# A change to a kernel

A Trainium2 kernel in raw Bass. Each change is traced through the code before it is run; then its result is given, and at the end why.

## The inputs

From the reference program:

~~~python
kernel_name = 'mk_adaln_ffn_d2_seqx_r8_6ee376'
~~~

The reference program's inputs, by name, type and shape:

~~~text
x: float32 [32, 128, 128]
fside_BxS_0: float32 [32, 128]
cond_1024: float32 [32, 128]
L0_cond_coeffs: float32 [3, 3, 3]
L0_ffn_Wg: float32 [128, 8]
L0_ffn_bg: float32 [8]
L0_ffn_W1: float32 [8, 128, 256]
L0_ffn_b1: float32 [8, 256]
L0_ffn_W2: float32 [8, 256, 128]
L0_ffn_b2: float32 [8, 128]
L1_cond_Wx: float32 [128, 128]
L1_cond_Wh: float32 [128, 128]
L1_cond_b: float32 [128]
L1_ffn_ln_scale: float32 [128]
L1_ffn_ln_bias: float32 [128]
L1_ffn_gate_w: float32 [8, 128]
L1_ffn_Wg: float32 [8, 128, 256]
L1_ffn_Wu: float32 [8, 128, 256]
L1_ffn_Wd: float32 [8, 256, 128]
L1_ffn_sWg: float32 [128, 256]
L1_ffn_sWu: float32 [128, 256]
L1_ffn_sWd: float32 [256, 128]
~~~

## The kernel

This version passes the check below. Parts that the changes do not touch are left out, as marked.

~~~python
from contextlib import ExitStack
import concourse.bass as bass
from concourse import mybir
ALU = mybir.AluOpType
ACT = mybir.ActivationFunctionType
F32 = mybir.dt.float32
F32R = mybir.dt.float32r
I32 = mybir.dt.int32
U32 = mybir.dt.uint32
AX_X = mybir.AxisListType.X
P = 128
B, T, D = 32, 128, 128
E, HID, TOPK = 8, 256, 2
NC = HID // P
STEPS = 16
BLK = STEPS * B
TOK = T * B
NB = TOK // BLK
NT = BLK // P
U0 = E * NC
W1 = NB * NC
LAG = 4
RING = 4
TEMP = 5.0
EPS0, EPS1, LN_EPS = 1e-9, 1e-5, 1e-5
NEG = -3.0e38
ROW_GATE, ROW_B1, ROW_LNS, ROW_LNB, ROW_CB, ROW_H0 = 0, 8, 24, 25, 26, 32
G_HI, G_LO, G_HI2 = 0, 32, 64
REGION = TOK + P
ROW = D + 2
SLOTS = TOPK * TOK // P + E
PAD_ROWS = E * REGION
PAD_DEST = 1.0e6
ROWS_RING, OUT_RING = 8, 4
UNROLL = 8
assert UNROLL == ROWS_RING
TABLE_LEAD = 2
ROWS_AT_COL = TABLE_LEAD + SLOTS
PADS_AT_COL = ROWS_AT_COL + SLOTS
CONSTS = {}
for _name, _size in (("ident", P), ("tri", P), ("ones", P), ("center", P), ("ramp", E), ("region", E), ("ids", NT * TOPK),
                     ("dest", SLOTS), ("full", TOK // P), ("upto", E * E), ("slot", SLOTS), ("mean", 1), ("power", NT), ("pad", ROW)):
    CONSTS[_name] = slice(sum(s.stop - s.start for s in CONSTS.values()),
                          sum(s.stop - s.start for s in CONSTS.values()) + _size)
CONST_COLS = CONSTS["pad"].stop
XT_AT, LOGIT_AT, GT_AT = 0, 8, 14
P_AT = {1: 2, 3: 1, 5: 0}
S_AT = {13: 2, 14: 1, 15: 0}
CENTER_AT, LOGIT1_AT, ROWS_AT, RANK_AT = 5, 8, 13, 0
LOGITS_IN, LOGITS_DONE, FIRST_CHOICE, SECOND_CHOICE, EXPS, GATES, META = 8, 9, 10, 10, 11, 12, 13
XP_AT = 5
HEAD = U0 - XP_AT
SCATTER_AT = 3
SPLIT_AT = 6
XP_AT = 5
HEAD = U0 - XP_AT
SCATTER_AT = 3
TAIL_STEPS = {0: tuple((NB - 2, s) for s in (11, 12, 13, 14)), 1: ((NB - 2, 15), None, None, None), 2: (None, None, (NB - 1, 0), (NB - 1, 1)),
              6: ((NB - 1, 14), (NB - 1, 15), None, None)}
for _w in range(3, 6):
    TAIL_STEPS[_w] = tuple((NB - 1, 4 * (_w - 3) + _k) for _k in (2, 3, 4, 5))
NO_STEPS = (None,) * 4
TAIL_XP = 2
TAIL_CENTER = {2: NB - 2, 7: NB - 1}
TAIL_LOGIT = {3: NB - 2, 8: NB - 1}
TAIL_ROWS = {4: NB - 2, 9: NB - 1}
TAIL_RANK = {1: NB - 3, 6: NB - 2, 11: NB - 1}
TAIL_COUNTS = 14
LOOP_LINKS = 28
def a_use(n):
    return 1 + 6 * n
def b_use(n):
    return 1 + 4 * n
def step_col(s):
    return (s % 4) * P + (s // 4) * B
def has(i, first):
    return not isinstance(i, int) or i >= first
class Chain:
    def __init__(self, eng, sem):
        self.eng, self.sem, self.base, self.n = eng, sem, 0, 0
    def __call__(self, ins):
        self.n += 1
        ins.then_inc(self.sem, 1)
        self.eng.wait_ge(self.sem, self.base + self.n)
    def at(self, base):
        self.base, self.n = base, 0
def constant_tables():
    import numpy as np
    p, c = np.arange(P)[:, None], np.zeros((P, CONST_COLS), np.float32)
    c[:, CONSTS["ident"]] = np.eye(P)
    c[:, CONSTS["tri"]] = p < np.arange(P)
    c[:, CONSTS["ones"]] = 1.0
    c[:, CONSTS["center"]] = np.eye(P) - 1.0 / D
    c[:, CONSTS["ramp"]] = E - np.arange(E)
    c[:, CONSTS["region"]] = REGION * np.arange(E)
    k = np.arange(NT * TOPK)
    c[:, CONSTS["ids"]] = p * NT + k // TOPK + (k % TOPK) * TOK
    c[:, CONSTS["dest"]] = TOPK * TOK + P * np.arange(SLOTS) + p
    c[:, CONSTS["full"]] = P * np.arange(TOK // P)
    c[:, CONSTS["upto"]] = np.tril(np.ones((E, E))).reshape(-1)
    c[:, CONSTS["slot"]] = np.arange(SLOTS)
    c[:, CONSTS["mean"]] = 1.0 / D
    c[:, CONSTS["power"]] = -0.5
    c[:, CONSTS["pad"].stop - 1] = PAD_DEST
    return c
def build(nc, consts, x, fside_BxS_0, cond_1024, L0_cond_coeffs, L0_ffn_Wg, L0_ffn_bg, L0_ffn_W1, L0_ffn_b1,
          L0_ffn_W2, L0_ffn_b2, L1_cond_Wx, L1_cond_Wh, L1_cond_b, L1_ffn_ln_scale, L1_ffn_ln_bias,
          L1_ffn_gate_w, L1_ffn_Wg, L1_ffn_Wu, L1_ffn_Wd, L1_ffn_sWg, L1_ffn_sWu, L1_ffn_sWd, out):
    regions = nc.dram_tensor("regions", (PAD_ROWS + P, ROW), F32, kind="Internal").ap()
    results = nc.dram_tensor("results", (TOPK * TOK + SLOTS * P, D), F32, kind="Internal").ap()
    with ExitStack() as ctx:
        def sb(name, shape, dt=F32):
            return ctx.enter_context(nc.sbuf_tensor(name, shape, dt))
        def sem(name):
            return ctx.enter_context(nc.semaphore(name))
        banks = ctx.enter_context(nc.psum_tensor("banks", [P, 8, BLK], F32))
        hidden, acc = banks[:, 0:2, :], banks[:, 2:4, :]
        gate_ps, bank_a, rnn_ps, bank_b = (banks[:, n, :] for n in (4, 5, 6, 7))
        pair_ps = ((banks[:, 0, :], banks[:, 1, :]), (gate_ps, bank_a))
        up_ps, result_ps = hidden, acc
        turned_ps, act_turned_ps = (gate_ps, bank_a), (rnn_ps, bank_b)
        split_w = sb("split_w", [P, 4 * U0 * P], F32R)
        w1_hi, w1_lo, w2_hi, w2_lo = (split_w[:, k * U0 * P:(k + 1) * U0 * P] for k in range(4))
        wgu_hi, wgu_lo = split_w[:, 0:2 * U0 * P], split_w[:, 2 * U0 * P:4 * U0 * P]
        wgu, wd = sb("wgu", [P, E * 2 * HID]), sb("wd", [P, E * HID])
        sw_raw = sb("sw_raw", [P, 3 * HID])
        sw_hi, sw_lo = sb("sw_hi", [P, 2 * HID], F32R), sb("sw_lo", [P, 2 * HID], F32R)
        wx, wh = sb("wx", [P, P]), sb("wh", [P, P])
        wgate0, gate_b0 = sb("wgate0", [P, E]), sb("gate_b0", [P, E])
        gate_b1, wgate1 = sb("gate_b1", [P, E]), sb("wgate1", [P, E])
        b2_raw, b2_hi, b2s = sb("b2_raw", [P, P]), sb("b2_hi", [P, P]), sb("b2s", [P, P], F32R)
        prow, pcol = sb("prow", [P, P]), sb("pcol", [P, P])
        const_sb = sb("const_sb", [P, CONST_COLS])
        const = {k: const_sb[:, s] for k, s in CONSTS.items()}
        ident = const["ident"]
        lnb_tile, sel = sb("lnb_tile", [P, P]), sb("sel", [P, E, P], F32R)
        coef, xpow = sb("coef", [96, 9]), sb("xpow", [96, D])
        ypow, scond = sb("ypow", [96, 2, T]), sb("scond", [96, 3, T])
        delta, sfac = sb("delta", [96, B]), sb("sfac", [96, 3, BLK])
        prep = sb("prep", [P, 3 * BLK])
        xin, zt, z = (prep[:, k * BLK:(k + 1) * BLK] for k in range(3))
        xT = sb("xT", [P, NB * BLK])
        hT = sb("hT", [P, (NB + 1) * BLK])
        base = sb("base", [P, NB, BLK])
        in_hi, in_lo = sb("in_hi", [P, 2 * BLK], F32R), sb("in_lo", [P, 2 * BLK], F32R)
        gT = sb("gT", [P, 2 * BLK], F32R)
        gates3 = sb("gates3", [P, NT, P])
        gate_sb = sb("gate_sb", [P, 2, BLK])
        actv, gated = sb("actv", [P, RING, BLK]), sb("gated", [P, RING, BLK])
        h_hi, h_lo = sb("h_hi", [P, RING, BLK], F32R), sb("h_lo", [P, RING, BLK], F32R)
        hc, hc2 = sb("hc", [P, BLK]), sb("hc2", [P, BLK])
        rt = {k: sb("rt_" + k, [P, 2 * NT, E]) for k in
              ("logit", "d", "score", "one1", "d2", "two", "mask", "th", "num", "den", "e", "g", "gate")}
        rs = {k: sb("rs_" + k, [P, 2 * NT]) for k in ("m1", "s1", "m2", "s2", "sum", "top", "den", "inv")}
        first, second, both = slice(0, NT), slice(NT, 2 * NT), slice(0, 2 * NT)
        var, rstd = sb("var", [P, NT]), sb("rstd", [P, NT])
        rank, picks = sb("rank", [P, NT, E]), [sb(f"pick{k}", [P, NT, E]) for k in range(TOPK)]
        choices, new_choices = sb("choices", [P, E]), sb("new_choices", [P, E])
        ids, pos_f = sb("ids", [P, NT, TOPK]), sb("pos_f", [P, NT, TOPK])
        hrow_last = prep[:, 0:NT * TOPK * ROW].rearrange("p (t k c) -> p t k c", t=NT, k=TOPK)
        hrows = [sb("hrow", [P, NT, TOPK, ROW]), hrow_last]
        poss = [sb(f"pos{k}", [P, NT, TOPK], U32) for k in range(2)]
        counts, ends, blocks = sb("counts", [P, E]), sb("ends", [P, E]), sb("blocks", [P, E])
        table = sb("table", [P, PADS_AT_COL + E], I32)
        def carve(buf, *shapes):
            at = 0
            for shape in shapes:
                size = shape[0] * shape[1]
                yield buf[:, at:at + size].rearrange("p (a b) -> p a b", a=shape[0])
                at += size
        filled, upto_v, passed, per_slot = carve(xT, (E, TOK // P), (E, E), (SLOTS, E), (3, SLOTS))
        slot_e, slot_row, starts = (per_slot[:, k, :] for k in range(3))
        rows, silu_row, act_row, act_col, y_row = carve(hT, (ROWS_RING, ROW), (2, HID), (2, HID), (2, HID), (OUT_RING, D))
        state_hi, state_lo = (w.rearrange("p (a b) -> p a b", a=2) for w in (in_hi[:, 0:2 * P], in_lo[:, 0:2 * P]))
        y_dest = sb("y_dest", [P, OUT_RING], U32)
        parts = split_w.bitcast(F32).rearrange("p (n k t) -> p n k t", n=NB, k=TOPK)
        state_tile = sw_raw[:, 0:BLK]
        w1_raw, w2_raw = (base.rearrange("p n t -> p (n t)")[:, k * U0 * P:(k + 1) * U0 * P] for k in range(2))
        (consts_in, params_in, cond_in, w1_in, w2_in, wgu_in, wd_in, shared_in, small_in, rnn_w_in, x_in, pads_done,
         scattered, y_out) = [
            sem(s) for s in ("consts_in", "params_in", "cond_in", "w1_in", "w2_in", "wgu_in", "wd_in", "shared_in",
                             "small_in", "rnn_w_in", "x_in", "pads_done", "scattered", "y_out")]
# ... lines 183 to 185 left out
        (a_ready, a_free, b_ready, b_free, hid_ready, gate_ready, gate_copied, down_done, acc_taken, rnn_ready, h_done) = [
            sem(s) for s in ("a_ready", "a_free", "b_ready", "b_free", "hid_ready", "gate_ready", "gate_copied",
                             "down_done", "acc_taken", "rnn_ready", "h_done")]
        (gelu_done, gated_done, hi_act, hi_dve, lo_done, z_split, d_ready, th_ready, gates_ready) = [
            sem(s) for s in ("gelu_done", "gated_done", "hi_act", "hi_dve", "lo_done", "z_split", "d_ready", "th_ready",
                             "gates_ready")]
        (var_ready, rstd_ready, chosen_ready, pos_ready, table_ready) = [
            sem(s) for s in ("var_ready", "rstd_ready", "chosen_ready", "pos_ready", "table_ready")]
        (q_cast, q_split, pair_ready, silu_done, prod_done, down1_done, base_done, wgu_cast, wgu_split, high_ready) = [
            sem(s) for s in ("q_cast", "q_split", "pair_ready", "silu_done", "prod_done", "down1_done", "base_done",
                             "wgu_cast", "wgu_split", "high_ready")]
        (turned, state_ready, up_ready, slot_silu, slot_prod, act_turned, act_copied, result_ready, y_ready, summed) = [
            sem(s) for s in ("turned", "state_ready", "up_ready", "slot_silu", "slot_prod", "act_turned", "act_copied",
                             "result_ready", "y_ready", "summed")]
        rows_in = [sem(f"rows_in{s}") for s in range(ROWS_RING)]
        results_out = [sem(f"results_out{s}") for s in range(OUT_RING)]
        parts_in = [sem(f"parts_in{n}") for n in range(NB)]
        dve_chain, scatter_go = sem("dve_chain"), sem("scatter_go")
        def cols(n):
            return bass.ds(n * BLK, BLK)
        def hcols(n, off=0, size=BLK):
            return bass.ds((n + 1) * BLK + off, size)
        def slot(n):
            return bass.ds((n % 2) * BLK, BLK)
        def acc_of(n):
            return acc.rearrange("p a n -> p (a n)")[:, slot(n)]
        def table_values(eng, at, count, most):
            return nc.values_load_multi_w_load_instructions(
                table[0:1, bass.ds(at, count)], engines=[eng.engine], min_val=0, max_val=most,
                skip_runtime_bounds_check_because="the vector engine clamped the table's values")[1]
        def wait_high(eng, i, u):
            eng.wait_ge(hi_dve if u % 2 else hi_act, U0 // 2 * i + u // 2 + 1)
        def layers_of(i, last):
            return not last, has(i, 2)
        def own(n):
            return 1 if isinstance(n, int) and n == NB - 1 else 0
        def shared(w, part, c):
            return w[:, part * HID + c * P:part * HID + (c + 1) * P]
        x_rows = x.rearrange("b (n q r) d -> n q b (r d)", n=NB, q=4)
        y_rows = out.rearrange("b (n q r) d -> n q b (r d)", n=NB, q=4)
        result_rows = results[0:TOPK * TOK, :].rearrange("(k n p r) d -> k n p (r d)", k=TOPK, n=NB, r=NT)
        block = ctx.enter_context(nc.Block())
        @block.sync
        def _(sp):
            def load_x(n):
                for q in range(4):
                    src = x_rows[n, q] if isinstance(n, int) else x_rows[bass.ds(n, 1), q].squeeze(0)
                    sp.dma_start(xin[q * B:(q + 1) * B, :], src).then_inc(x_in, 16)
            def load_rows(it, reused):
                first_rows = table_values(sp, ROWS_AT_COL + it * UNROLL, UNROLL, PAD_ROWS)
                for s, row in enumerate(first_rows):
                    if reused:
                        sp.wait_ge(y_ready, (it - 1) * UNROLL + s + 1)
                    sp.dma_start(rows[:, s, :], regions[bass.ds(row, P), :]).then_inc(rows_in[s], 16)
            sp.dma_start(const_sb[:, :], consts).then_inc(consts_in, 16)
            load_x(0)
            sp.wait_ge(cleared, 2)
            sp.dma_start(prow[ROW_H0:ROW_H0 + B, :], cond_1024).then_inc(params_in, 16)
            sp.dma_start(prow[ROW_B1:ROW_B1 + U0, :], L0_ffn_b1.rearrange("e (c h) -> (e c) h", c=NC)).then_inc(params_in, 16)
            sp.dma_start(prow[ROW_GATE:ROW_GATE + E, :], L1_ffn_gate_w).then_inc(params_in, 16)
            for row, v in ((ROW_LNS, L1_ffn_ln_scale), (ROW_LNB, L1_ffn_ln_bias), (ROW_CB, L1_cond_b)):
                sp.dma_start(prow[row:row + 1, :], v.rearrange("(o d) -> o d", o=1)).then_inc(params_in, 16)
            sp.dma_start(wgate0[:, :], L0_ffn_Wg).then_inc(small_in, 16)
            sp.dma_start(gate_b0[:, :], L0_ffn_bg.rearrange("(o e) -> o e", o=1).partition_broadcast(P).squeeze(1)).then_inc(small_in, 16)
            for row in (G_HI, G_LO, G_HI2):
                sp.dma_start(b2_raw[row:row + E, :], L0_ffn_b2).then_inc(small_in, 16)
            sp.dma_start(wx[:, :], L1_cond_Wx).then_inc(rnn_w_in, 16)
            sp.dma_start(wh[:, :], L1_cond_Wh).then_inc(rnn_w_in, 16)
            sp.wait_ge(a_ready, a_use(0) + 1)
            load_x(1)
            sp.dma_start(sw_raw[:, 0:HID], L1_ffn_sWg).then_inc(shared_in, 16)
            sp.dma_start(sw_raw[:, HID:2 * HID], L1_ffn_sWu).then_inc(shared_in, 16)
            sp.dma_start(sw_raw[:, 2 * HID:].rearrange("p (c d) -> p c d", c=NC), L1_ffn_sWd.rearrange("(c h) d -> h c d", c=NC)).then_inc(shared_in, 16)
            wgu_v = wgu.rearrange("p (e g h) -> p e g h", e=E, g=2)
            sp.dma_start(wgu_v[:, :, 0, :], L1_ffn_Wg.rearrange("e d h -> d e h")).then_inc(wgu_in, 16)
            sp.dma_start(wgu_v[:, :, 1, :], L1_ffn_Wu.rearrange("e d h -> d e h")).then_inc(wgu_in, 16)
            for c in range(NC):
                sp.dma_start(wd.rearrange("p (e c d) -> p e c d", c=NC, d=D)[:, :, c, :],
                             L1_ffn_Wd[:, c * P:(c + 1) * P, :].rearrange("e h d -> h e d")).then_inc(wd_in, 16)
            sp.wait_ge(consts_in, 16)
            sp.dma_start(regions[PAD_ROWS:PAD_ROWS + P, :], const["pad"]).then_inc(pads_done, 16)
            with sp.Fori(2, NB) as n:
                sp.wait_ge(a_ready, a_use(n - 1) + 1)
                load_x(n)
            sp.wait_ge(table_ready, 1)
            for row in table_values(sp, PADS_AT_COL, E, PAD_ROWS - P):
                sp.dma_start(regions[bass.ds(row, P), :], const["pad"]).then_inc(pads_done, 16)
            sp.wait_ge(scattered, 16 * NB * NT * TOPK)
            sp.wait_ge(pads_done, 16 * (E + 1))
            load_rows(0, False)
            with sp.Fori(1, SLOTS // UNROLL) as it:
                load_rows(it, True)
            for landed in results_out:
                sp.wait_ge(landed, 16 * SLOTS // OUT_RING)
            for n in range(NB):
                sp.dma_start(parts[:, n, :, :], result_rows[:, n].rearrange("k p c -> p k c")).then_inc(parts_in[n], 16)
            sp.wait_ge(y_out, NB * 4 * 16)
        @block.gpsimd
        def _(pool):
            pool.memset(prow[:, :], 0.0).then_inc(cleared, 1)
            pool.memset(b2_raw[:, :], 0.0).then_inc(cleared, 1)
            pool.memset(gates3[:, :, :], 0.0).then_inc(cleared, 1)
            pool.wait_ge(consts_in, 16)
            def inv_std(n):
                pool.wait_ge(var_ready, n + 1)
                pool.tensor_tensor(rstd[:, :], var[:, :], const["power"], ALU.pow).then_inc(rstd_ready, 1)
            def scatter(n, t, k):
                if t == 0 and k == 0:
                    pool.wait_ge(b_free, b_use(n) + 3)
                    pool.wait_ge(pos_ready, n + 1)
                    pool.sem_inc(scatter_go, 1)
                pool.indirect_dma_start(regions, bass.IndirectOffsetOnAxis(ap=poss[own(n)][:, t, k:k + 1], axis=0),
                                        hrows[own(n)][:, t, k, :], None).then_inc(scattered, 16)
            def low0(i, u):
                k = U0 * i + u
                wait_high(pool, i, u)
                if has(k, RING):
                    pool.wait_ge(down_done, k + 1 - RING)
                pool.tensor_tensor(h_lo[:, u % RING, :], gated[:, u % RING, :],
                                   h_hi[:, u % RING, :].bitcast(F32), ALU.subtract).then_inc(lo_done, 1)
            def body0(i):
                for u in range(U0):
                    low0(i, u)
                    if has(i, 2) and u == LOGITS_IN - 1:
                        inv_std(i - 2)
                    if has(i, 3) and SCATTER_AT <= u < SCATTER_AT + NT * TOPK:
                        scatter(i - 3, *divmod(u - SCATTER_AT, TOPK))
            def scatter_block(n):
                for t in range(NT):
                    if t == NT // 2 and n + 1 < NB:
                        inv_std(n + 1)
                    for k in range(TOPK):
                        scatter(n, t, k)
            for c in range(NC):
                half = slice(c * E * P, (c + 1) * E * P)
                pool.wait_ge(w2_cast, c + 1)
                pool.tensor_tensor(w2_lo[:, half], w2_raw[:, half], w2_hi[:, half].bitcast(F32),
                                   ALU.subtract).then_inc(w2_split, 1)
            for i in range(3):
                body0(i)
            with pool.Fori(3, NB - 1) as i:
                body0(i)
            body0(NB - 1)
            for n in range(NB - 3, NB):
                scatter_block(n)
            def scatter_result(j, s):
                pool.wait_ge(y_ready, j + 1)
                pool.sem_inc(scatter_go, 1)
                pool.indirect_dma_start(results, bass.IndirectOffsetOnAxis(ap=y_dest[:, s:s + 1], axis=0),
                                        y_row[:, s, :], None).then_inc(results_out[s], 16)
            with pool.Fori(0, SLOTS // UNROLL) as it:
                for s in range(UNROLL):
                    scatter_result(it * UNROLL + s, s % OUT_RING)
        @block.scalar
        def _(act):
            for g in range(3):
                part = slice(32 * g, 32 * g + 32)
                act.dma_start(coef[part, :], L0_cond_coeffs[g].rearrange("b c -> (b c)").partition_broadcast(32)).then_inc(cond_in, 16)
                act.dma_start(ypow[part, 0, :], cond_1024).then_inc(cond_in, 16)
                if g:
                    act.dma_start(xpow[part, :], fside_BxS_0).then_inc(cond_in, 16)
            for e0 in (0, E // 2):
                act.dma_start(w1_raw.rearrange("p (e h) -> p e h", e=E)[:, e0:e0 + E // 2, :],
                              L0_ffn_W1[e0:e0 + E // 2].rearrange("e d h -> d e h")).then_inc(w1_in, 16)
            for c in range(NC):
                act.dma_start(w2_raw.rearrange("p (e c d) -> p e c d", c=NC, d=D)[:, :, c, :],
                              L0_ffn_W2[:, c * P:(c + 1) * P, :].rearrange("e h d -> h e d")).then_inc(w2_in, 16)
            def copy_a(use, dst, size=BLK):
                act.wait_ge(a_ready, use + 1)
                nc.scalar.copy(dst, bank_a[:, 0:size]).then_inc(a_free, 1)
            def gelu(i, u):
                k = U0 * i + u
                act.wait_ge(hid_ready, k + 1)
                if has(k, RING):
                    act.wait_ge(gated_done, k + 1 - RING)
                nc.scalar.activation(actv[:, u % RING, :], hidden[:, u % 2, :], ACT.Gelu,
                                     bias=pcol[:, ROW_B1 + u:ROW_B1 + u + 1]).then_inc(gelu_done, 1)
            def copy_gate(i, e):
                g = E * i + e
                act.wait_ge(gate_ready, g + 1)
                if has(g, 2):
                    act.wait_ge(gated_done, U0 * i + NC * (e - 1))
                nc.scalar.copy(gate_sb[:, e % 2, :], gate_ps[:, :]).then_inc(gate_copied, 1)
            def tanh_step(n, s):
                act.wait_ge(rnn_ready, STEPS * n + s + 1)
                nc.scalar.activation(hT[:, hcols(n, step_col(s), B)], rnn_ps[:, step_col(s):step_col(s) + B],
                                     ACT.Tanh, bias=pcol[:, ROW_CB:ROW_CB + 1]).then_inc(h_done, 1)
            def router_tanh(r, layers):
                act.wait_ge(d_ready, r + 1)
                for layer in layers:
                    part, temp = (first, TEMP) if layer == 0 else (second, 1.0)
                    ins = nc.scalar.activation(rt["th"][:, part, :], rt["d"][:, part, :], ACT.Tanh, scale=0.5 / temp)
                ins.then_inc(th_ready, 1)
            def round0(i, u):
                k = U0 * i + u
                act.wait_ge(gated_done, k + 1)
                if has(k, RING):
                    act.wait_ge(down_done, k + 1 - RING)
                nc.scalar.copy(h_hi[:, u % RING, :], gated[:, u % RING, :]).then_inc(hi_act, 1)
            def centered(n):
                act.wait_ge(b_ready, b_use(n) + 1)
                nc.scalar.copy(state_tile, hT[:, hcols(n)])
                nc.scalar.copy(hc[:, :], bank_b[:, :])
                nc.scalar.activation(hc2[:, :], bank_b[:, :], ACT.Square).then_inc(b_free, 1)
            def copy_rows(n):
                act.wait_ge(b_ready, b_use(n) + 3)
                if own(n) == 0 and has(n, 1):
                    act.wait_ge(scattered, 16 * NT * TOPK * n)
                src = bank_b.rearrange("p (t d) -> p t d", t=NT)
                nc.scalar.copy(hrows[own(n)][:, :, 0, 0:D], src)
                nc.scalar.copy(hrows[own(n)][:, :, 1, 0:D], src).then_inc(b_free, 1)
            def cast_state(n):
                act.wait_ge(h_done, STEPS * (n + 1) + 1)
                if n < 2:
                    act.wait_ge(hid_ready, U0 * (NB - 1 + n))
                else:
                    act.wait_ge(pair_ready, NC * (n - 1))
                nc.scalar.copy(in_hi[:, slot(n)], hT[:, hcols(n)]).then_inc(q_cast, 1)
            def body0(i, last=False):
                for u in range(U0):
                    gelu(i, u)
                    if not last and u == GT_AT + 1:
                        if has(i, 1):
                            act.wait_ge(down_done, U0 * i)
                        copy_a(a_use(i + 1) + 5, gT[:, slot(i + 1)])
                    if u % NC == 0:
                        copy_gate(i, u // NC)
                    else:
                        round0(i, u - 1)
                    if not last and u == XT_AT:
                        copy_a(a_use(i + 1), xT[:, cols(i + 1)])
                    if u == FIRST_CHOICE:
                        router_tanh(i + 1, [k for k in range(2) if layers_of(i, last)[k]])
                    if has(i, 2):
                        if u < XP_AT:
                            tanh_step(i - 2, HEAD + u)
                        if u == CENTER_AT:
                            centered(i - 2)
                    if has(i, 1) and u >= XP_AT:
                        tanh_step(i - 1, u - XP_AT)
                    if has(i, 2) and u == ROWS_AT + 1:
                        copy_rows(i - 2)
                    if isinstance(i, int) and i == 0 and u == SPLIT_AT:
                        act.wait_ge(shared_in, 48)
                        nc.scalar.copy(sw_hi[:, :], sw_raw[:, 0:2 * HID]).then_inc(shared_cast, 1)
                    if last and u == SPLIT_AT:
                        cast_state(0)
            def cast_wgu(e):
                act.wait_ge(wgu_in, 32)
                act.wait_ge(hid_ready, U0 * NB)
                cols_e = slice(e * 2 * HID, (e + 1) * 2 * HID)
                nc.scalar.copy(wgu_hi[:, cols_e], wgu[:, cols_e]).then_inc(wgu_cast, 1)
            def silu(w):
                act.wait_ge(pair_ready, w + 1)
                if w < RING:
                    act.wait_ge(gated_done, U0 * (NB - 1) + U0 - RING + w + 1)
                else:
                    act.wait_ge(prod_done, w + 1 - RING)
                nc.scalar.activation(actv[:, w % RING, :], pair_ps[w % 2][0], ACT.Silu).then_inc(silu_done, 1)
            def copy_base(n):
                act.wait_ge(down1_done, NC * (n + 1))
                nc.scalar.copy(base[:, n, :], acc_of(n)).then_inc(base_done, 1)
            def tail():
                for w in range(W1):
                    steps = [step for step in TAIL_STEPS.get(w, NO_STEPS) if step]
                    for step in steps[0:1]:
                        tanh_step(*step)
                    silu(w)
                    for step in steps[1:]:
                        tanh_step(*step)
                    if w % NC == 0 and w // NC + 1 < NB:
                        cast_state(w // NC + 1)
                    if w in TAIL_CENTER:
                        centered(TAIL_CENTER[w])
                    if w - 1 in TAIL_ROWS:
                        copy_rows(TAIL_ROWS[w - 1])
                    if w - 1 in TAIL_LOGIT:
                        router_tanh(TAIL_LOGIT[w - 1] + 3, [1])
                    if w % NC == 0 and w >= 2 * NC:
                        copy_base(w // NC - 2)
                    if w >= W1 - E:
                        cast_wgu(w - (W1 - E))
                copy_base(NB - 2)
                copy_base(NB - 1)
            def round_turned(j, s, first):
                act.wait_ge(turned, j + 1)
                if not (first and s < 2):
                    act.wait_ge(up_ready, j - 1)
                nc.scalar.copy(state_hi[:, s % 2, :], turned_ps[s % 2][:, 0:P]).then_inc(high_ready, 1)
            def slot_silu_of(j, s, first):
                act.wait_ge(up_ready, j + 1)
                if not (first and s < 2):
                    act.wait_ge(slot_prod, j - 1)
                nc.scalar.activation(silu_row[:, s % 2, :], up_ps[:, s % 2, 0:HID], ACT.Silu).then_inc(slot_silu, 1)
            def copy_act(j, s, first):
                act.wait_ge(act_turned, j + 1)
                if not (first and s < 2):
                    act.wait_ge(result_ready, j - 1)
                nc.scalar.copy(act_col[:, s % 2, :], act_turned_ps[s % 2][:, 0:HID]).then_inc(act_copied, 1)
            def slots(it, first=False, last=False):
                for s in range(UNROLL):
                    j = it * UNROLL + s
                    slot_silu_of(j, s, first)
                    if not (last and s >= UNROLL - 2):
                        round_turned(j + 2, s + 2, first)
                    if not (first and s == 0):
                        copy_act(j - 1, s - 1, first)
            copy_a(0, pcol[:, :], P)
            copy_a(a_use(0), xT[:, cols(0)])
            for h in range(2):
                act.wait_ge(w1_in, 32)
                for e in range(E // 2 * h, E // 2 * (h + 1)):
                    nc.scalar.copy(w1_hi[:, e * HID:(e + 1) * HID], w1_raw[:, e * HID:(e + 1) * HID]).then_inc(w1_cast, 1)
            act.wait_ge(w2_in, 32)
            for c in range(NC):
                half = slice(c * E * P, (c + 1) * E * P)
                nc.scalar.copy(w2_hi[:, half], w2_raw[:, half]).then_inc(w2_cast, 1)
            router_tanh(0, [0])
            copy_a(a_use(0) + 5, gT[:, slot(0)])
            for i in range(3):
                body0(i)
            with act.Fori(3, NB - 1) as i:
                body0(i)
            body0(NB - 1, last=True)
            tail()
            round_turned(0, 0, True)
            round_turned(1, 1, True)
            slots(0, first=True)
            with act.Fori(1, SLOTS // UNROLL - 1) as it:
                slots(it)
            slots(SLOTS // UNROLL - 1, last=True)
            copy_act(SLOTS - 1, UNROLL - 1, False)
            for n in range(NB):
                act.wait_ge(summed, n + 1)
                for q in range(4):
                    act.dma_start(y_rows[n, q], base[q * B:(q + 1) * B, n, :]).then_inc(y_out, 16)
        @block.vector
        def _(dve):
            link = Chain(dve, dve_chain)
            def per_tile(v, part=both):
                return v[:, part].unsqueeze(2).to_broadcast([P, part.stop - part.start, E])
            def per_expert(v, part=first):
                return v[:, :].unsqueeze(1).to_broadcast([P, part.stop - part.start, E])
            def factor(n, c):
                if has(n, 1):
                    dve.wait_ge(a_ready, a_use(n - 1) + 4 - c)
                src = scond[:, c, bass.ds(n * STEPS, STEPS)].rearrange("p (q r) -> p r q", q=4)
                dve.tensor_tensor(
                    sfac[:, c, :].rearrange("p (r q b) -> p r q b", r=4, q=4),
                    src.unsqueeze(3).to_broadcast([96, 4, 4, B]),
                    delta[:, :].unsqueeze(1).unsqueeze(1).to_broadcast([96, 4, 4, B]),
                    ALU.mult).then_inc(sfac_ready, 1)
# ... lines 538 to 555 left out
            def logits0(n):
                use = a_use(n) + 4
                dve.wait_ge(a_ready, use + 1)
                dve.tensor_tensor(rt["logit"][:, first, :], bank_a[:, 0:NT * E].rearrange("p (t e) -> p t e", e=E),
                                  per_expert(gate_b0), ALU.add).then_inc(a_free, 1)
            def variance1(n):
                dve.wait_ge(b_ready, b_use(n) + 2)
                dve.tensor_scalar(var[:, :], bank_b[:, NT * E:NT * E + NT], LN_EPS, None, ALU.add).then_inc(var_ready, 1)
            def logits1(n):
                use = b_use(n) + 1
                dve.wait_ge(rstd_ready, n + 1)
                dve.tensor_tensor(rt["logit"][:, second, :], bank_b[:, 0:NT * E].rearrange("p (t e) -> p t e", e=E),
                                  per_tile(rstd, first), ALU.mult).then_inc(b_free, 1)
                dve.wait_ge(b_free, use + 1)
                link(dve.tensor_tensor(rt["logit"][:, second, :], rt["logit"][:, second, :], per_expert(gate_b1), ALU.add))
            def less_maximum(r, part):
                link(dve.tensor_reduce(rs["m1"][:, part], rt["logit"][:, part, :], AX_X, ALU.max))
                dve.tensor_tensor(rt["d"][:, part, :], rt["logit"][:, part, :], per_tile(rs["m1"], part), ALU.subtract).then_inc(d_ready, 1)
            def first_choice(r, part):
                d, score, one1, d2 = (rt[k][:, part, :] for k in ("d", "score", "one1", "d2"))
                ramp = per_expert(const["ramp"], part)
                dve.wait_ge(d_ready, r + 1)
                link(dve.scalar_tensor_tensor(out=score, in0=d, scalar=0.0, in1=ramp, op0=ALU.is_ge, op1=ALU.mult))
                link(dve.tensor_reduce(rs["s1"][:, part], score, AX_X, ALU.max))
                link(dve.tensor_tensor(one1, score, per_tile(rs["s1"], part), ALU.is_equal))
                link(dve.scalar_tensor_tensor(out=d2, in0=one1, scalar=NEG, in1=d, op0=ALU.mult, op1=ALU.add))
                link(dve.tensor_reduce(rs["m2"][:, part], d2, AX_X, ALU.max))
            def second_choice(part):
                score, d2, two = (rt[k][:, part, :] for k in ("score", "d2", "two"))
                ramp = per_expert(const["ramp"], part)
                link(dve.tensor_tensor(score, d2, per_tile(rs["m2"], part), ALU.is_equal))
                link(dve.tensor_tensor(score, score, ramp, ALU.mult))
                link(dve.tensor_reduce(rs["s2"][:, part], score, AX_X, ALU.max))
                link(dve.tensor_tensor(two, score, per_tile(rs["s2"], part), ALU.is_equal))
                link(dve.tensor_tensor(rt["mask"][:, part, :], rt["one1"][:, part, :], two, ALU.add))
            def exps(r, part):
                th, num, den, e, g = (rt[k][:, part, :] for k in ("th", "num", "den", "e", "g"))
                dve.wait_ge(th_ready, r + 1)
                link(dve.tensor_scalar(den, th, -1.0, 1.0, ALU.mult, ALU.add))
                dve.reciprocal(den, den)
                link(dve.tensor_scalar(num, th, 1.0, None, ALU.add))
                link(dve.tensor_tensor(e, num, den, ALU.mult))
                link(dve.tensor_tensor(g, e, rt["mask"][:, part, :], ALU.mult))
# ... lines 599 to 609 left out
            def gates0(n):
                gate, hi = rt["gate"][:, first, :], gates3[:, :, G_HI:G_HI + E]
                dve.tensor_copy(gates3[:, :, G_HI2:G_HI2 + E].bitcast(F32R), gate)
                link(dve.tensor_copy(hi.bitcast(F32R), gate))
                dve.tensor_tensor(gates3[:, :, G_LO:G_LO + E], gate, hi, ALU.subtract).then_inc(gates_ready, 1)
            def gates1(n):
                if has(n, 1):
                    dve.wait_ge(chosen_ready, n)
                    if own(n) == 0:
                        dve.wait_ge(scattered, 16 * NT * TOPK * n)
                hrow = hrows[own(n)]
                for k, chosen in enumerate(("one1", "two")):
                    ins = dve.tensor_tensor(picks[k][:, :, :], rt["gate"][:, second, :], rt[chosen][:, second, :], ALU.mult)
                link(ins)
                for k in range(TOPK):
                    dve.tensor_reduce(hrow[:, :, k, D:D + 1].squeeze(2), picks[k][:, :, :], AX_X, ALU.add)
                link(dve.tensor_copy(hrow[:, :, :, D + 1:D + 2].squeeze(3), ids[:, :, :]))
                dve.tensor_scalar(ids[:, :, :], ids[:, :, :], float(BLK), None, ALU.add).then_inc(chosen_ready, 1)
            def positions(n):
# ... lines 629 to 637 left out
                dve.tensor_tensor(choices[:, :], choices[:, :], new_choices[:, :], ALU.add)
                for k in range(TOPK):
                    ins = dve.tensor_reduce(pos_f[:, :, k:k + 1].squeeze(2), picks[k][:, :, :], AX_X, ALU.add)
                link(ins)
                dve.tensor_copy(poss[own(n)][:, :, :], pos_f[:, :, :]).then_inc(pos_ready, 1)
            def gate0(i, u):
                k = U0 * i + u
                dve.wait_ge(gelu_done, k + 1)
                dve.wait_ge(gate_copied, E * i + u // NC + 1)
                if has(k, RING):
                    dve.wait_ge(lo_done, k + 1 - RING)
                dve.tensor_tensor(gated[:, u % RING, :], actv[:, u % RING, :], gate_sb[:, (u // NC) % 2, :],
                                  ALU.mult).then_inc(gated_done, 1)
            def round0(i, u):
                k = U0 * i + u
                dve.wait_ge(gated_done, k + 1)
                if has(k, RING):
                    dve.wait_ge(down_done, k + 1 - RING)
                dve.tensor_copy(h_hi[:, u % RING, :], gated[:, u % RING, :]).then_inc(hi_dve, 1)
            def residual0(n):
                dve.wait_ge(down_done, U0 * (n + 1))
                dve.tensor_tensor(xT[:, cols(n)], acc_of(n), xT[:, cols(n)], ALU.add).then_inc(acc_taken, 1)
            def split_state(n):
                dve.wait_ge(q_cast, n + 1)
                dve.tensor_tensor(in_lo[:, slot(n)], hT[:, hcols(n)], in_hi[:, slot(n)].bitcast(F32),
                                  ALU.subtract).then_inc(q_split, 1)
            def body0(i, last=False):
                layer0, layer1 = layers_of(i, last)
                part = slice(0 if layer0 else NT, 2 * NT if layer1 else NT)
                for u in range(U0):
                    gate0(i, u)
                    if has(i, 3) and u == RANK_AT + 1:
                        positions(i - 3)
                    if has(i, 1) and u == LAG - 1:
                        residual0(i - 1)
                    if layer0 and u in P_AT:
                        condition(i + 1, P_AT[u])
                    if u == LOGITS_IN:
                        if layer0:
                            logits0(i + 1)
                        if layer1:
                            variance1(i - 2)
                    if layer0 or layer1:
                        if u == LOGITS_DONE:
                            if layer1:
                                logits1(i - 2)
                            if layer0:
                                dve.wait_ge(a_free, a_use(i + 1) + 5)
                            less_maximum(i + 1, part)
                        if u == FIRST_CHOICE:
                            first_choice(i + 1, part)
                        if u == SECOND_CHOICE:
                            second_choice(part)
                        if u == EXPS:
                            exps(i + 1, part)
                        if u == GATES:
                            gates(part)
                            if layer0:
                                gates0(i + 1)
                        if u == META and layer1:
                            gates1(i - 2)
                    if not (isinstance(i, int) and i + 2 >= NB) and u in S_AT:
                        factor(i + 2, S_AT[u])
                    if isinstance(i, int) and i == 0 and u == SPLIT_AT:
                        dve.wait_ge(shared_cast, 1)
                        dve.tensor_tensor(sw_lo[:, :], sw_raw[:, 0:2 * HID], sw_hi[:, :].bitcast(F32), ALU.subtract).then_inc(shared_split, 1)
                    if last and u == SPLIT_AT:
                        split_state(0)
                    if u % 2:
                        round0(i, u)
            def multiply(w):
                dve.wait_ge(silu_done, w + 1)
                if w < RING:
                    dve.wait_ge(lo_done, U0 * (NB - 1) + U0 - RING + w + 1)
                else:
                    dve.wait_ge(down1_done, w + 1 - RING)
                dve.tensor_tensor(gated[:, w % RING, :], actv[:, w % RING, :], pair_ps[w % 2][1], ALU.mult).then_inc(prod_done, 1)
            def split_wgu(e):
                dve.wait_ge(wgu_cast, e + 1)
                dve.wait_ge(down_done, U0 * NB)
                cols_e = slice(e * 2 * HID, (e + 1) * 2 * HID)
                dve.tensor_tensor(wgu_lo[:, cols_e], wgu[:, cols_e], wgu_hi[:, cols_e].bitcast(F32), ALU.subtract).then_inc(wgu_split, 1)
# ... lines 720 to 770 left out
            def split_turned(j, s, first):
                dve.wait_ge(high_ready, j + 1)
                if not (first and s < 2):
                    dve.wait_ge(up_ready, j - 1)
                dve.tensor_tensor(state_lo[:, s % 2, :], turned_ps[s % 2][:, 0:P], state_hi[:, s % 2, :].bitcast(F32),
                                  ALU.subtract).then_inc(state_ready, 1)
            def multiply_slot(j, s, first):
                dve.wait_ge(slot_silu, j + 1)
                if not (first and s < 2):
                    dve.wait_ge(act_turned, j - 1)
                dve.tensor_tensor(act_row[:, s % 2, :], silu_row[:, s % 2, :], up_ps[:, s % 2, HID:2 * HID],
                                  ALU.mult).then_inc(slot_prod, 1)
            def gate_result(it, s):
                j = it * UNROLL + s
                dve.wait_ge(result_ready, j + 1)
                if has(it, 1) or s >= OUT_RING:
                    dve.wait_ge(results_out[s % OUT_RING], 16 * (it * (UNROLL // OUT_RING) + s // OUT_RING))
                row = rows[:, s % ROWS_RING, :]
                dve.tensor_tensor(y_dest[:, s % OUT_RING:s % OUT_RING + 1], row[:, D + 1:D + 2],
                                  const["dest"][:, bass.ds(j, 1)], ALU.min)
                dve.tensor_scalar(y_row[:, s % OUT_RING, :], result_ps[:, s % 2, 0:D], row[:, D:D + 1], None,
                                  ALU.mult).then_inc(y_ready, 1)
            def slots(it, first=False, last=False):
                for s in range(UNROLL):
                    j = it * UNROLL + s
                    multiply_slot(j, s, first)
                    if not (last and s >= UNROLL - 2):
                        split_turned(j + 2, s + 2, first)
                    if s >= 2:
                        gate_result(it, s - 2)
                    elif not first:
                        gate_result(it - 1, UNROLL - 2 + s)
            def add_parts(n):
                dve.wait_ge(parts_in[n], 16)
                link(dve.tensor_tensor(base[:, n, :], base[:, n, :], parts[:, n, 0, :], ALU.add))
                dve.tensor_tensor(base[:, n, :], base[:, n, :], parts[:, n, 1, :], ALU.add).then_inc(summed, 1)
# ... lines 807 to 863 left out
            body0(NB - 2)
            body0(NB - 1, last=True)
            tail()
            make_table()
# ... lines 868 to 870 left out
            with dve.Fori(1, SLOTS // UNROLL - 1) as it:
                slots(it)
            slots(SLOTS // UNROLL - 1, last=True)
            gate_result(SLOTS // UNROLL - 1, UNROLL - 2)
            gate_result(SLOTS // UNROLL - 1, UNROLL - 1)
# ... lines 876 to 878 left out
        def _(pe):
            def mm(dst, w, v, start=True, stop=True, **kw):
                return nc.tensor.matmul(dst, w, v, start=start, stop=stop, **kw)
            def turn(bank, tiles, ready):
                for t, tile in enumerate(tiles):
                    ins = nc.tensor.transpose(bank[:, t * P:(t + 1) * P], tile, ident)
                ins.then_inc(ready, 1)
            def input_block(n):
                pe.wait_ge(x_in, 64 * (n + 1))
                pe.wait_ge(a_free, a_use(n))
                turn(bank_a, [xin[:, t * P:(t + 1) * P] for t in range(NT)], a_ready)
            def factor_product(n, c):
                pe.wait_ge(sfac_ready, 3 * n + 3 - c)
                pe.wait_ge(a_free, a_use(n) + 3 - c)
                mm(bank_a, xpow[:, :], sfac[:, c, :]).then_inc(a_ready, 1)
            def logits0(n):
                pe.wait_ge(z_split, n + 1)
                pe.wait_ge(a_free, a_use(n) + 4)
                for t in range(NT):
                    ins = mm(bank_a[:, t * E:(t + 1) * E], z[:, t * P:(t + 1) * P], wgate0[:, :])
                ins.then_inc(a_ready, 1)
            def turn_gates(n):
                pe.wait_ge(gates_ready, n + 1)
                pe.wait_ge(a_free, a_use(n) + 5)
                turn(bank_a, [gates3[:, t, :] for t in range(NT)], a_ready)
            def spread_gate(i, e):
                g = E * i + e
                if e == 0:
                    pe.wait_ge(a_free, a_use(i) + 6)
                if has(g, 1):
                    pe.wait_ge(gate_copied, g)
                mm(gate_ps, sel[:, e, :], gT[:, slot(i)]).then_inc(gate_ready, 1)
# ... lines 911 to 937 left out
            def rnn_input(n):
                pe.wait_ge(acc_taken, n + 1)
                pe.wait_ge(h_done, STEPS * n + 1)
                mm(rnn_ps, wx[:, :], xT[:, cols(n)], stop=False, skip_group_check=True)
            def rnn_step(n, s):
                pe.wait_ge(h_done, STEPS * n + s + 1)
                prev = hT[:, hcols(n, step_col(s - 1), B)] if s else hT[:, hcols(n - 1, step_col(STEPS - 1), B)]
                mm(rnn_ps[:, step_col(s):step_col(s) + B], wh[:, :], prev, start=False, stop=True,
                   skip_group_check=True).then_inc(rnn_ready, 1)
            def center_state(n):
                pe.wait_ge(h_done, STEPS * (n + 1) + 1)
                pe.wait_ge(b_free, b_use(n))
                mm(bank_b, const["center"], hT[:, hcols(n)]).then_inc(b_ready, 1)
            def logits1(n):
                pe.wait_ge(b_free, b_use(n) + 1)
                for t in range(NT):
                    mm(bank_b[:, t * E:(t + 1) * E], hc[:, t * P:(t + 1) * P], wgate1[:, :])
                    ins = mm(bank_b[:, NT * E + t:NT * E + t + 1], hc2[:, t * P:(t + 1) * P], const["mean"])
                ins.then_inc(b_ready, 1)
            def state_rows(n):
                pe.wait_ge(b_free, b_use(n) + 2)
                turn(bank_b, [state_tile[:, t * P:(t + 1) * P] for t in range(NT)], b_ready)
            def ranks(n):
# ... lines 961 to 967 left out
                mm(dst.rearrange("p (t e) -> p t e", e=E), const["ones"], choices[:, :].unsqueeze(1).to_broadcast([P, NT, E]),
                   start=False, skip_group_check=True).then_inc(b_ready, 1)
            def body0(i, last=False):
                for u in range(U0):
                    hidden0(i, u)
                    if u % NC == 0:
                        spread_gate(i, u // NC)
                    if not last:
                        if u == XT_AT:
                            input_block(i + 1)
                        if u in P_AT:
                            factor_product(i + 1, P_AT[u])
                        if u == LOGIT_AT:
                            logits0(i + 1)
                        if u == GT_AT:
                            turn_gates(i + 1)
                    if has(i, 2):
                        if u == CENTER_AT:
                            center_state(i - 2)
                        if u == LOGIT1_AT:
                            logits1(i - 2)
                        if u == ROWS_AT:
                            state_rows(i - 2)
                    if has(i, 3) and u == RANK_AT:
                        ranks(i - 3)
                    if has(i, 1) and u == XP_AT:
                        rnn_input(i - 1)
                    if u >= LAG:
                        down0(i, u - LAG)
                    elif has(i, 1):
                        down0(i - 1, U0 - LAG + u)
                    if has(i, 2) and u < XP_AT:
                        rnn_step(i - 2, HEAD + u)
                    if has(i, 1) and u >= XP_AT:
                        rnn_step(i - 1, u - XP_AT)
            def pair(w, within):
                n, c = divmod(w, NC)
                pe.wait_ge(q_split, n + 1)
                if w == 0:
# ... lines 1007 to 1020 left out
            def down1(w, step=None):
                n, c = divmod(w, NC)
                if c == 0:
                    pe.wait_ge(acc_taken, n + 1)
# ... lines 1025 to 1069 left out
            def turn_rows(it, s):
                it, s = (it, s) if s < UNROLL else (it + 1, s - UNROLL)
                j = it * UNROLL + s
                pe.wait_ge(rows_in[s], 16 * (it + 1))
                if has(it, 1) or s >= 2:
                    pe.wait_ge(state_ready, j - 1)
                nc.tensor.transpose(turned_ps[s % 2][:, 0:P], rows[:, s, 0:D], ident).then_inc(turned, 1)
            def gate_and_up(j, s, e, first):
                pe.wait_ge(state_ready, j + 1)
                if not (first and s < 2):
                    pe.wait_ge(slot_prod, j - 1)
                expert = bass.ds(e * 2 * HID, 2 * HID)
                mm(up_ps[:, s % 2, :], state_hi[:, s % 2, :], wgu_hi[:, expert], stop=False)
                mm(up_ps[:, s % 2, :], state_hi[:, s % 2, :], wgu_lo[:, expert], start=False, stop=False)
                mm(up_ps[:, s % 2, :], state_lo[:, s % 2, :], wgu_hi[:, expert], start=False).then_inc(up_ready, 1)
            def turn_act(j, s, first):
                pe.wait_ge(slot_prod, j + 1)
                if not (first and s < 2):
                    pe.wait_ge(act_copied, j - 1)
                turn(act_turned_ps[s % 2], [act_row[:, s % 2, c * P:(c + 1) * P] for c in range(NC)], act_turned)
            def slot_down(j, s, e, first):
                pe.wait_ge(act_copied, j + 1)
                if not (first and s < 2):
                    pe.wait_ge(y_ready, j - 1)
                for c in range(NC):
                    ins = mm(result_ps[:, s % 2, 0:D], act_col[:, s % 2, c * P:(c + 1) * P],
                             wd[:, bass.ds(e * HID + c * P, P)], start=(c == 0), stop=(c == NC - 1))
                ins.then_inc(result_ready, 1)
            def slots(it, first=False, last=False):
                experts = table_values(pe, it * UNROLL, UNROLL + 2, E - 1)
                for s in range(UNROLL):
                    j = it * UNROLL + s
                    if not (last and s >= UNROLL - 2):
                        turn_rows(it, s + 2)
                    gate_and_up(j, s, experts[s + 2], first)
                    if not (first and s < 1):
                        turn_act(j - 1, (s - 1) % UNROLL, first)
                    if not (first and s < 2):
                        slot_down(j - 2, (s - 2) % UNROLL, experts[s], first)
                return experts
# ... lines 1110 to 1124 left out
            with pe.Fori(3, NB - 1) as i:
                body0(i)
            body0(NB - 1, last=True)
            tail()
            pe.wait_ge(base_done, NB)
# ... lines 1130 to 1138 left out
            with pe.Fori(1, SLOTS // UNROLL - 1) as it:
                slots(it)
            experts = slots(SLOTS // UNROLL - 1, last=True)
            turn_act(SLOTS - 1, UNROLL - 1, False)
            slot_down(SLOTS - 2, UNROLL - 2, experts[UNROLL], False)
            slot_down(SLOTS - 1, UNROLL - 1, experts[UNROLL + 1], False)
INPUTS = ("x", "fside_BxS_0", "cond_1024", "L0_cond_coeffs", "L0_ffn_Wg", "L0_ffn_bg", "L0_ffn_W1", "L0_ffn_b1",
          "L0_ffn_W2", "L0_ffn_b2", "L1_cond_Wx", "L1_cond_Wh", "L1_cond_b", "L1_ffn_ln_scale", "L1_ffn_ln_bias",
          "L1_ffn_gate_w", "L1_ffn_Wg", "L1_ffn_Wu", "L1_ffn_Wd", "L1_ffn_sWg", "L1_ffn_sWu", "L1_ffn_sWd")
def kernel(**inputs):
# ... lines 1149 to 1153 left out
    for name, a in [("consts", constant_tables())] + [(n, np.ascontiguousarray(inputs[n])) for n in INPUTS]:
        arrays[f"in_{name}"] = a
        args.append(nc.dram_tensor(f"in_{name}", a.shape, mybir.dt.from_np(a.dtype), kind="ExternalInput").ap())
    out = nc.dram_tensor("out", (B, T, D), F32, kind="ExternalOutput").ap()
# ... lines 1158 to 1161 left out
~~~

## The check

Each version is built for the chip and then run in the instruction-level simulator with its race detector on. The run must end, and the outputs must be finite and agree with the reference within bounds. A version can fail by a data race, a semaphore race, a deadlock, NaN or inf, wrong values, a read of memory that it has not written, or a refusal by the build. The simulator fills memory that was never written with NaN and refuses most reads of bytes that still belong to an earlier tile.

## Change 1, to the kernel above

~~~diff
--- before.py
+++ after.py
@@ -43,18 +43,15 @@
     CONSTS[_name] = slice(sum(s.stop - s.start for s in CONSTS.values()),
                           sum(s.stop - s.start for s in CONSTS.values()) + _size)
 CONST_COLS = CONSTS["pad"].stop
-XT_AT, LOGIT_AT, GT_AT = 0, 8, 14
+XT_AT, LOGIT_AT, GT_AT = 0, 8, 15
 P_AT = {1: 2, 3: 1, 5: 0}
 S_AT = {13: 2, 14: 1, 15: 0}
-CENTER_AT, LOGIT1_AT, ROWS_AT, RANK_AT = 5, 8, 13, 0
+CENTER_AT, LOGIT1_AT, ROWS_AT, RANK_AT = 5, 8, 14, 1
 LOGITS_IN, LOGITS_DONE, FIRST_CHOICE, SECOND_CHOICE, EXPS, GATES, META = 8, 9, 10, 10, 11, 12, 13
-XP_AT = 5
-HEAD = U0 - XP_AT
-SCATTER_AT = 3
 SPLIT_AT = 6
 XP_AT = 5
 HEAD = U0 - XP_AT
-SCATTER_AT = 3
+SCATTER_AT = (3, 4, 5, 6, 10, 11, 12, 13)
 TAIL_STEPS = {0: tuple((NB - 2, s) for s in (11, 12, 13, 14)), 1: ((NB - 2, 15), None, None, None), 2: (None, None, (NB - 1, 0), (NB - 1, 1)),
               6: ((NB - 1, 14), (NB - 1, 15), None, None)}
 for _w in range(3, 6):
@@ -308,8 +305,8 @@
                     low0(i, u)
                     if has(i, 2) and u == LOGITS_IN - 1:
                         inv_std(i - 2)
-                    if has(i, 3) and SCATTER_AT <= u < SCATTER_AT + NT * TOPK:
-                        scatter(i - 3, *divmod(u - SCATTER_AT, TOPK))
+                    if has(i, 3) and u in SCATTER_AT:
+                        scatter(i - 3, *divmod(SCATTER_AT.index(u), TOPK))
             def scatter_block(n):
                 for t in range(NT):
                     if t == NT // 2 and n + 1 < NB:
@@ -404,7 +401,7 @@
             def body0(i, last=False):
                 for u in range(U0):
                     gelu(i, u)
-                    if not last and u == GT_AT + 1:
+                    if not last and u == U0 - 1:
                         if has(i, 1):
                             act.wait_ge(down_done, U0 * i)
                         copy_a(a_use(i + 1) + 5, gT[:, slot(i + 1)])
~~~

### Trace

1. The hunks, in order.
   - Constants: `GT_AT` 14→15 (PE `turn_gates`, bank_a, gates3). `ROWS_AT` 13→14 (PE `state_rows`, ACT `copy_rows`, bank_b, state_tile, hrows). `RANK_AT` 0→1 (PE `ranks`, DVE `positions`, bank_b, poss). One copy of the duplicated `XP_AT`, `HEAD` and `SCATTER_AT` goes. `SCATTER_AT` becomes the tuple (3, 4, 5, 6, 10, 11, 12, 13).
   - Pool `body0`: the scatter slots follow the tuple (`scattered`, `scatter_go`, regions).
   - ACT `body0`: the gT copy's condition becomes `u == U0 - 1`.

2. Sizes. BLK = 512, NB = 4096/512 = 8, NT = 4, TOPK = 2, NC = 2, U0 = 16. One block makes NT·TOPK = 8 scatters, each adding 16 to `scattered`, so 128 a block. The tuple has 8 entries. `divmod(index, 2)` gives (0,0), (0,1), … (3,1) once each, so every row is scattered and the tuple supports `.index`. The removed duplicates leave XP_AT = 5 and HEAD = 11 defined.

3. GT_AT. The ACT copy was at 14 + 1 = 15 and is now at U0 - 1 = 15, so it stays in place. Does PE at u = 15 still supply it? PE issues `hidden0(i, 15)`, then `turn_gates(i+1)`, which waits `gates_ready` i+2 from DVE u = 12 and `a_free` from `logits0` at DVE u = 8. ACT at u = 15 first needs `hid_ready` for u = 15, issued before the transpose, and then `a_ready` from the transpose. No arrow goes back from ACT's copy to that transpose. gT's next reader, `spread_gate(i+1, 0)`, waits `a_use(i+1) + 6`, which the copy supplies, and its old readers are covered by `down_done` ≥ 16i. The move closes.

4. ROWS_AT. PE turns state_tile at u = 14, after `pe.wait_ge(b_free, b_use(n) + 2)`. ACT reads bank_b at u = 15 after `b_ready` `b_use(n) + 3`. state_tile is next overwritten by `centered` at CENTER_AT of the next trip, which follows `copy_rows` on ACT, itself gated on that transpose's `b_ready`. The data is ordered. `copy_rows(n)` also waits `scattered` ≥ 128n; this is looked at again with the scatters.

5. RANK_AT. PE runs `ranks(i-3)` at u = 1 and DVE runs `positions(i-3)` at u = 2. The first scatter on Pool at u = 3 needs `pos_ready` i-2. Pool's `low0(i, 3)` before it needs DVE `round0(i, 3)`, which comes after `positions` in DVE order, so nothing points back. Parts of `ranks` and `positions` are left out; only their printed increments and places are used.

6. Scatter timing, i = 3, the first trip with `has(i, 3)`. Pool runs `low0(3, u)` before the scatter of the same u. Scatters of block 0 come at u = 3, 4, 5, 6, bringing `scattered` to 64, then at u = 10, 11, 12, bringing it to 112, and the eighth at u = 13 brings it to 128. Previously the eighth was at u = 3 + 7 = 10. Who needs the full 128, and at what point?

7. DVE body 3, u = 13 = META. `layer1` holds, so `gates1(1)` runs. n = 1 gives `has(n, 1)` true and `own(1)` = 0, so the printed lines run:
   `dve.wait_ge(chosen_ready, n)` and `dve.wait_ge(scattered, 16 * NT * TOPK * n)`, that is `scattered` ≥ 128.
   If the index is a loop variable, `has` is True and `own` is 0, with the same result. So DVE at u = 13 needs the eighth scatter of block 0, issued by Pool at its own u = 13.

8. What does Pool need before that scatter? `low0(3, 13)` calls `wait_high(pool, 3, 13)`. As u is odd, the wait is `hi_dve` ≥ 8·3 + 6 + 1 = 31. `hi_dve` is raised only by DVE `round0` on odd u. Trips 0 to 2 give 24, and u = 1, 3, 5, 7, 9, 11 of trip 3 give 6 more, making 30. The 31st is `round0(3, 13)`.

9. Where is `round0(3, 13)` in the DVE stream? In `body0` the line `if u == META and layer1: gates1(i - 2)` stands before `if u % 2: round0(i, u)` at the end of the same pass. So DVE waits for `scattered` = 128 with `hi_dve` at 30, while Pool waits for `hi_dve` = 31 with `scattered` at 112. Could either engine overtake its wait? The waits stand in each engine's own instruction stream, and the Trainium skill's PSUM page says the ScalarE, VectorE and GpSimdE queues are strict FIFO, so neither later instruction gets past. No other printed code raises `scattered` or `hi_dve`; the scatters in `scatter_block` follow all of Pool's bodies. The cycle is closed.

10. Did the old code hold here? With its last scatter at u = 10, Pool needed `hi_act` for u = 10 and nothing of DVE's u = 13, so the wait at META could be met. The new 11 and 12 slots alone would also pass (DVE `round0(3, 11)` precedes META). Only the entry 13 joins the two waits.

11. Remaining place: ACT `copy_rows(1)` at u = 15 also waits 128, but it stands behind u = 13 and is a consequence. Could a race appear before trip 3? Trips 0 to 2 have no scatter or ranks; only the gate and row turns move, and steps 3 and 4 close those on `gates_ready`, `a_free`, `b_ready` and `b_free`.

12. Weighing: the cycle between `gates1(1)` on DVE and `low0(3, 13)` on Pool is met in trip 3 on every schedule, whatever the left-out lines do, since every wait and increment in it is printed. The forecast is a deadlock: the run stops with DVE, Pool and then the engines behind them waiting.

Verdict before the run: it deadlocks (chance of passing: 3 in 100).

### Result

The version deadlocked.

~~~text
DeadlockException: Deadlock detected!
simulate(): machine quiescent with 7 timeline(s) still parked — deadlock:
  Core 0: DVE waits for PL, PL waits for DVE.
  The program has branches, so an instruction said to be still to come may never run.
  Core 0: DVE is stuck at I-3203 (TensorTensor, kernel.py:619): scattered (Sem112) is 112 and must be >= 128. PL I-545 (DMACopy, kernel.py:294) adds 16 on each pass of its loop, and PL is stuck in that loop at I-625; 39 more instructions would add to it.
  Core 0: PL is stuck at I-625 (RegisterAlu, just before kernel.py:301): hi_dve (Sem138) is 30 and must be >= 31. DVE I-2910 (TensorCopy, kernel.py:653) adds 1 on each pass of its loop, and DVE is stuck in that loop at I-3203; 23 more instructions would add to it.
  Core 0: PE is stuck at I-7298 (FusedRegOps, just before kernel.py:878): h_done (Sem134) is 43 and must be >= 44. ACT I-1325 (Activation, kernel.py:368) adds 1 on each pass of its loop, and ACT is stuck in that loop at I-1632; 52 more instructions would add to it.
  Core 0: SP is stuck at I-7202 (FusedRegOps, just before kernel.py:230): a_ready (Sem124) is 32 and must be >= 38. PE I-4977 (Matmult, kernel.py:881) adds 1 on each pass of its loop, and PE is stuck in that loop at I-7298; 5 more instructions would add to it.
  Core 0: ACT is stuck at I-1632 (EventSemaphore, just before kernel.py:381): gated_done (Sem136) is 62 and must be >= 63. DVE I-2885 (TensorTensor, kernel.py:646) adds 1 on each pass of its loop, and DVE is stuck in that loop at I-3203; 47 more instructions would add to it.
~~~

## Trying a fix

Steps 7 to 9 of the trace found this: the message's scattered 112 against 128 at kernel.py:619 is the wait in gates1(1), and hi_dve 30 against 31 is Pool's wait in low0(3, 13). The tuple's entry 13 must become a slot before META.

~~~diff
--- before.py
+++ after.py
@@ -52,5 +52,5 @@
 XP_AT = 5
 HEAD = U0 - XP_AT
-SCATTER_AT = (3, 4, 5, 6, 10, 11, 12, 13)
+SCATTER_AT = (3, 4, 5, 6, 9, 10, 11, 12)
 TAIL_STEPS = {0: tuple((NB - 2, s) for s in (11, 12, 13, 14)), 1: ((NB - 2, 15), None, None, None), 2: (None, None, (NB - 1, 0), (NB - 1, 1)),
               6: ((NB - 1, 14), (NB - 1, 15), None, None)}
~~~

The eighth scatter now follows low0(i, 12), which needs hi_act from ACT's round0(i, 12); that rests on gate0(i, 12), ahead of META. DVE's last needed rounding, u = 11, precedes META too. Eight entries remain, so each block still adds 128. Slot 9 needs round0(i, 9), which is free of the scatter count. The main risk is a fault in the later ROWS_AT, RANK_AT or GT_AT slots that the early stop hid, partly in left-out lines. Chance of passing: 88 in 100.

The patched version passed the check.

The pass confirms that eight slots ending at u = 12 clear the cycle, with `GT_AT`, `ROWS_AT` and `RANK_AT` kept at their new values; no run tested those three alone, and the patched version was not run on a chip. The patch cures the fault and adds no wait. It gives up slot 13 and narrows the pause between the two groups of four scatters from slots 7 to 9 to slots 7 and 8.

## Why change 1 failed

Two streams deadlock when each waits ahead of the increment that the other needs. The rule comes from the code: these are plain semaphore waits in each engine's own instruction stream, not a checker rule, so a chip would hang too (not run). The wait in `gates1` also stood in the passing kernel, where the last scatter at u = 10 needed no DVE increment made after META.

The trace in hindsight. Steps 7 to 9 decided it, and they hold against the message. Step 10's claim that slots 11 and 12 can be met rested partly on `hidden0` and `down0`, which are left out; the patched version uses both slots and passes, which bears it out.

The patched version also keeps `GT_AT` at 15, `ROWS_AT` at 14 and `RANK_AT` at 1, in line with steps 3 to 5.

To carry over. When a scatter is moved to a later step of an interleaved loop, find each wait that needs its count, and check that nothing its issuing engine waits for up to that scatter depends, directly or through another engine, on an increment that comes after such a wait in the waiting engine's stream.
